# Bulk prefill of the DRAM table h1_table from x on the sync queue, with its own semaphore and a matching wait before the ScalarE table stores

A Trainium2 kernel in raw Bass, reviewed for correctness before it was run.

## The reference

~~~python
import numpy as np
import jax
import jax.numpy as jnp
def _softmax(x, axis=-1):
    return jax.nn.softmax(x, axis=axis)
def _gelu(x):
    return jax.nn.gelu(x, approximate=True)
def _silu(x):
    return jax.nn.silu(x)
def _sigmoid(x):
    return jax.nn.sigmoid(x)
def _layernorm(x, axis=-1, eps=1e-05):
    m = jnp.mean(x, axis=axis, keepdims=True)
    v = jnp.var(x, axis=axis, keepdims=True)
    return (x - m) / jnp.sqrt(v + eps)
def _scatter_add(tgt, idx, src, axis=0):
    return tgt.at[idx].add(src)
def _segment_sum(src, seg, n):
    return jax.ops.segment_sum(src, seg, n)
kernel_name = 'mk_adj_preln_d2_adj_r2_5b7474'
def setup_inputs(seed: int=0):
    np.random.seed(seed)
    _w = jnp.asarray
    def _rec_inputs():
        import jax
        import jax.numpy as jnp
        _gk = jax.random.key(seed)
        x = -0.000929 + 1 * jax.random.normal(jax.random.fold_in(_gk, 1), (4096, 128), jnp.float32)
        _w = (1.0 + jnp.arange(4096, dtype=jnp.float32)) ** (-0.5)
        _w = _w / _w.mean()
        _pij = jnp.clip(0.000976562 * _w[:, None] * _w[None, :], 0.0, 1.0)
        _a = jax.random.uniform(jax.random.fold_in(_gk, 2), (4096, 4096)) < _pij
        adj = _a.astype(jnp.int32)
        return (x, adj)
    x, adj = _rec_inputs()
    def _L0_gnn_setup():
        import jax, jax.numpy as jnp
        import numpy as np
        NEG_INF = -9000000000000000.0
        ALPHA = 0.2
        key = jax.random.key(seed)
        k1, k2, k3, k4 = jax.random.split(key, 4)
        N, F_IN, H, D = (4096, 128, 4, 32)
        h = jax.random.normal(k1, (N, F_IN), dtype=jnp.float32)
        adj = jax.random.randint(k2, (N, N), 0, 2, dtype=jnp.int32)
        W = jax.random.normal(k3, (F_IN, H * D), dtype=jnp.float32) * (1.0 / np.sqrt(F_IN))
        a = jax.random.normal(k4, (1, H, 2 * D), dtype=jnp.float32)
        return {'h': h, 'adj': adj, 'W': W, 'a': a}
    _L0_gnn_all = _L0_gnn_setup()
    _L0_gnn_in = {k: v for k, v in _L0_gnn_all.items() if k in ('W', 'a')}
    del _L0_gnn_all
    def _L1_gnn_setup():
        import jax, jax.numpy as jnp
        import numpy as np
        from jax import lax
        N = 4096
        D = 128
        CHUNK = 128
        key = jax.random.key(seed)
        k1, k2 = jax.random.split(key)
        x = jax.random.normal(k1, (N, D), dtype=jnp.float32)
        adj = jax.random.randint(k2, (N, N), 0, 2, dtype=jnp.int32)
        return {'x': x, 'adj': adj}
    _L1_gnn_all = _L1_gnn_setup()
    _L1_gnn_in = {k: v for k, v in _L1_gnn_all.items() if k in ()}
    del _L1_gnn_all
    return {'x': x, 'adj': adj, 'L0_gnn_W': _L0_gnn_in['W'], 'L0_gnn_a': _L0_gnn_in['a']}
def reference(x, adj, L0_gnn_W, L0_gnn_a):
    import jax
    import jax.numpy as jnp
    def _L0_gnn_ref(h, adj, W, a):
        import jax, jax.numpy as jnp
        import numpy as np
        NEG_INF = -9000000000000000.0
        ALPHA = 0.2
        N = h.shape[0]
        H = a.shape[1]
        D = a.shape[2] // 2
        Wh = (h @ W).reshape(N, H, D)
        a_src = a[0, :, :D]
        a_dst = a[0, :, D:]
        s_src = jnp.einsum('nhd,hd->nh', Wh, a_src)
        s_dst = jnp.einsum('nhd,hd->nh', Wh, a_dst)
        e = s_src[:, None, :] + s_dst[None, :, :]
        e = jnp.where(e >= 0, e, ALPHA * e)
        e = jnp.where(adj[:, :, None] > 0, e, NEG_INF)
        attention = jax.nn.softmax(e, axis=1)
        h_prime = jnp.einsum('ijh,jhd->ihd', attention, Wh)
        return jax.nn.elu(h_prime.reshape(N, H * D))
    def _L1_gnn_ref(x, adj):
        import jax, jax.numpy as jnp
        import numpy as np
        from jax import lax
        N = 4096
        D = 128
        CHUNK = 128
        n, d = x.shape
        neg = jnp.finfo(x.dtype).min
        adj_chunks = adj.reshape(n // CHUNK, CHUNK, n)
        def step(carry, a):
            mask = a != 0
            masked = jnp.where(mask[:, :, None], x[None, :, :], neg)
            m = jnp.max(masked, axis=1)
            has_nbr = jnp.any(mask, axis=1)
            out = jnp.where(has_nbr[:, None], m, jnp.zeros((), x.dtype))
            return (carry, out)
        _, out = lax.scan(step, None, adj_chunks)
        return out.reshape(n, d)
    h = jnp.maximum(_layernorm(x, axis=-1), 0.0)
    x = x + _L0_gnn_ref(h, adj, L0_gnn_W, L0_gnn_a)
    h = jnp.maximum(_layernorm(x, axis=-1), 0.0)
    x = x + _L1_gnn_ref(h, adj)
    return x
_drawn_inputs = setup_inputs
def setup_inputs(seed=0):
    import zlib
    import numpy as np
    out = dict(_drawn_inputs(seed))
    spreads = {}
    factors = {}
    for name, (base, spread) in spreads.items():
        noise = np.random.default_rng([zlib.crc32(name.encode()), seed]).standard_normal(out[name].shape)
        drawn = base * np.exp(spread * noise) if base else spread * noise
        out[name] = jnp.asarray(drawn.astype(out[name].dtype))
    for name, factor in factors.items():
        out[name] = (out[name] * factor).astype(out[name].dtype)
    return out
~~~

## The kernel before

This version passed the check below.

Parts that the change does not touch are left out, as marked.

~~~python
import itertools
from contextlib import ExitStack
import concourse.bass as bass
from concourse import mybir
F32 = mybir.dt.float32
I32 = mybir.dt.int32
I16 = mybir.dt.int16
BF16 = mybir.dt.bfloat16
F16 = mybir.dt.float16
ALU = mybir.AluOpType
ACT = mybir.ActivationFunctionType
AX = mybir.AxisListType.X
P = 128
ALPHA = 0.2
NEG_INF = -9000000000000000.0
EPS = 1e-05
class Chain:
    def __init__(self, eng, sem, base=0):
        self.eng, self.sem, self.base, self.n = eng, sem, base, 0
    def step(self, ins):
        self.n += 1
        ins.then_inc(self.sem, 1)
        self.eng.wait_ge(self.sem, self.base + self.n)
def general_path(nc, x, adj, W, a, out):
    N, D = x.shape
    H = a.shape[1]
    HD = a.shape[2] // 2
    T = N // P
    TG = 4
    NGRP = T // TG
    WX = D + 2 * H
    x_v = x.rearrange("(t p) d -> p t d", p=P)
    out_v = out.rearrange("(t p) d -> p t d", p=P)
    with ExitStack() as top:
        def sb(name, shape, dt=F32):
            return top.enter_context(nc.sbuf_tensor(name, shape, dt))
        ps = top.enter_context(nc.psum_tensor("ps", [P, 8, 512], F32))
# ... lines 38 to 58 left out
        def layernorm(tag, load_x):
            with ExitStack() as ctx:
                def sem(name):
                    return ctx.enter_context(nc.semaphore(f"{tag}_{name}"))
# ... lines 63 to 81 left out
                G = 8
                NC_ = T // G
# ... lines 84 to 162 left out
        def dense_attention():
            with ExitStack() as ctx:
                def sem(name):
                    return ctx.enter_context(nc.semaphore(f"g0_{name}"))
# ... lines 167 to 170 left out
                C = T // 4
                STEPS = 2 + H * 6 + 4
# ... lines 173 to 243 left out
        def dense_max():
            with ExitStack() as ctx:
                def sem(name):
                    return ctx.enter_context(nc.semaphore(f"g1_{name}"))
                NB = 4
# ... lines 249 to 288 left out
FAR = 10 * P
STRIPS = 8
RESIDUES = [(16, 0, 4), (24, 4, 2), (28, 6, 2)]
# ... lines 292 to 319 left out
BITS = 8
BIG = 1e30
WORD = 2.0 ** -25
# ... lines 323 to 372 left out
def edge_path(nc, x, adj, W, a, out, top, missed):
    N, D = x.shape
    H = a.shape[1]
    HD = a.shape[2] // 2
    T = N // P
    WX = D + 2 * H
    C = N // BITS
    plan = Plan(T)
    RING = plan.ring
    NV, NB, NBT = plan.n, plan.blocks, plan.nb
    MAXB = max(g[5] for g in plan.units)
    NA = 6
    wh_table = nc.dram_tensor("wh_table", [N, WX], F32).ap()
    h1_table = nc.dram_tensor("h1_table", [N, D], F32).ap()
    def sb(name, shape, dt=F32):
        return top.enter_context(nc.sbuf_tensor(name, shape, dt))
    ps = top.enter_context(nc.psum_tensor("psf", [P, 8, 512], F32))
# ... lines 390 to 400 left out
    keep_table = nc.dram_tensor("keep_table", [NB, P], BF16).ap()
    EARLY = [plan.unit_block0[4], plan.unit_block0[6]]
    Q = 4
    EG = -(-EARLY[-1] // Q)
    early = adjt[:, :, :].rearrange("p a n -> p (a n)").bitcast(F32)[:, NB * P // 2:NB * P // 2 + EG * Q * P].rearrange("p (b d) -> p b d", d=P)
    early_in = [top.enter_context(nc.semaphore(f"early_in{g}")) for g in range(EG)]
    def edge_attention():
      with ExitStack() as ctx:
        def sbl(name, shape, dt=F32):
            return ctx.enter_context(nc.sbuf_tensor(name, shape, dt))
        def sem(name):
            return ctx.enter_context(nc.semaphore(name))
        U = max(len(b) for b in plan.batches)
        XW = max(len(b) * (plan.wide(k) + plan.third(k, H)) for k, b in enumerate(plan.batches))
        SK = max(sum(u[5] for u in b) * b[0][3] for b in plan.batches)
        UK = max(len(b) * b[0][3] for b in plan.batches)
        SIZE = max(plan.size)
        Rm = sbl("Rm", [P, RING, P], BF16)
        OQ = sbl("OQ", [P, RING, P])
        G = sbl("G", [P, RING, WX])
        near = sbl("near", [P, SIZE * P], F16)
        iota2 = sbl("iota2", [P, MAXB * P], I16)
        slots = sbl("slots", [P, 32], I16)
        hn = G[:, 0:T, 0:D]
        whsum = G[:, 40:44, 0:D]
        hTb = OQ[:, 0:8, :]
        whx = OQ[:, 24:24 + -(-T * WX // P), :].rearrange("p a b -> p (a b)")[:, 0:T * WX].rearrange("p (t w) -> p t w", w=WX)
        tri = sbl("tri", [P, P])
        packw = sbl("packw", [P, BITS, P], F16)
        keepT = sbl("keepT", [P, 2, P], BF16)
        ones_b = sbl("ones_b", [1, P], F16)
        cnum = sbl("cnum", [1, C], F16)
        avg = sbl("avg", [P, P])
        maskk = sbl("maskk", [P, BITS], I32)
        qpos = sbl("qpos", [P, MAXB])
        rown = sbl("rown", [P, 1])
        X = sbl("X", [P, 2, XW])
        Xb = sbl("Xb", [P, 2, XW], BF16)
        s3 = sbl("s3", [P, 3, T, H], BF16)
        s3b = sbl("s3b", [P, U, H], BF16)
        wd = sbl("wd", [P, plan.word_room])
        wi = sbl("wi", [P, UK], I32)
        cand = sbl("cand", [P, UK * BITS], I32)
        valid = sbl("valid", [P, 3, UK])
        mid = sbl("mid", [P, U])
        per_n = sbl("per_n", [P, U])
        part = sbl("part", [P, max(len(b) * b[0][4] for b in plan.batches)])
        place = sbl("place", [P, max(plan.size[k] * max(1, plan.steps(k)) for k in range(plan.nb))])
        slot_q = sbl("slot_q", [P, SIZE])
        eq = sbl("eq", [P, 2, SK], BF16)
        sq = sbl("sq", [P, RING, H])
        jq = sbl("jq", [P, 3, SIZE])
        e = sbl("e", [P, 24, H])
        SCANNED = max(plan.size[2:])
        HALO = 32
        LINE = P + 2 * HALO
        assert max(b[0][3] for b in plan.batches[2:]) <= HALO and SCANNED * H <= P
        ee = sbl("ee", [P, 2, SCANNED + 2, H])
        ends = sbl("ends", [P, 2, 2, SCANNED + 2, H], BF16)
        stops = sbl("stops", [SCANNED * H, 2, 2 * LINE], BF16)
        upto = sbl("upto", [SCANNED * H, LINE])
        mline = sbl("mline", [SCANNED * H, LINE])
        dq = sbl("dq", [P, RING, H])
        E2 = sbl("E2", [P, SK * H])
        em = sbl("em", [P, UK, H])
        prod = E2[:, 0:SK]
        wsel = sbl("wsel", [P, max(len(b) * b[0][3] for b in plan.batches if 8 * b[0][4] > b[0][3])])
        mv = sbl("mv", [P, 8, H])
        mrow = sbl("mrow", [P, U, H])
        mrem = sbl("mrem", [P, U, H])
        m3 = sbl("m3", [P, 2, U, 3, H], BF16)
        sums = sbl("sums", [P, T])
        high = sbl("high", [P, NB])
        totals = sbl("totals", [P, 4])
        none = sbl("none", [P, T])
        ag = sbl("ag", [P, 2, U, D + H])
        den = sbl("den", [P, U, H])
        hp = sbl("hp_f", [P, U, D])
        ex = sbl("ex", [P, U, D])
        dnone = sbl("dnone", [P, U, P], BF16)
        h1b = sbl("h1b", [P, U, D])
        mwh = sbl("mwh", [P, D + H])
        mwh3 = sbl("mwh3", [P, 3, D + H], BF16)
        stats = sbl("stats", [P, 8, 6])
        agg = sbl("agg", [P, T, 2])
        veps = sbl("veps", [P, T])
        rstd = sbl("rstd", [P, T])
        half = sbl("half", [P, T])
        bias = sbl("bias", [P, T])
        wx = OQ[:, 12:14, :].rearrange("p a b -> p (a b)")[:, 0:WX]
        abc = OQ[:, 8:10, :].rearrange("p a b -> p (a b)")
        wa = OQ[:, 10:12, :].rearrange("p a b -> p (a b)").rearrange("p (h s d) -> p h s d", h=H, s=2)
        w_in, x_in = sem("w_in"), [sem(f"x_in{c}") for c in range(4)]
        adj_in = [sem(f"adj_in{b}") for b in range(NA)]
        packed, words_used, words_summed = sem("packed"), sem("words_used"), sem("words_summed")
        consts, pchain, chain = sem("consts"), sem("pchain"), sem("chain")
        packw_ready, wx_ready = sem("packw_ready"), sem("wx_ready")
        var0_ready, rstd0_ready, c0_ready = sem("var0_ready"), sem("rstd0_ready"), sem("c0_ready")
        tr0_done, hT_ready, mm0_done, whx_ready = sem("tr0_done"), sem("hT_ready"), sem("mm0_done"), sem("whx_ready")
        wh_stored, ident_ready, summed, c0_pool = sem("wh_stored"), sem("ident_ready"), sem("summed"), sem("c0_pool")
        mean_done, mean_ready, s_copied = sem("mean_done"), sem("mean_ready"), sem("s_copied")
        mean_split = sem("mean_split")
        x_ready, off_done, r_ready, xb_ready = sem("x_ready"), sem("off_done"), sem("r_ready"), sem("xb_ready")
        mid_ready, near_ready = sem("mid_ready"), sem("near_ready")
        none_ready, dnone_ready = sem("none_ready"), sem("dnone_ready")
        sel_read, sel_done, oqt_done, oq_ready, idx_ready = sem("sel_read"), sem("sel_done"), sem("oqt_done"), sem("oq_ready"), sem("idx_ready")
        gathered = [sem(f"gathered{b}") for b in range(2)]
        e2_ready, rowe_done, max_ready, mback_done = sem("e2_ready"), sem("rowe_done"), sem("max_ready"), sem("mback_done")
        lr_ready, lines_done, ends_ready, mline_ready, mline_done = (sem("lr_ready"), sem("lines_done"), sem("ends_ready"),
                                                                     sem("mline_ready"), sem("mline_done"))
        d_ready, p_ready, g_ready, agg_done = sem("d_ready"), sem("p_ready"), sem("g_ready"), sem("agg_done")
        ag_ready = sem("ag_ready")
        keep_ready, keep_turned, keep_copied, keep_stored, flags_in = (sem("keep_ready"), sem("keep_turned"), sem("keep_copied"),
                                                                       sem("keep_stored"), sem("flags_in"))
        hp_ready, ex_ready, var1_ready, rstd1_ready = sem("hp_ready"), sem("ex_ready"), sem("var1_ready"), sem("rstd1_ready")
        h1_ready, h1_stored, h1_late = sem("h1_ready"), sem("h1_stored"), [sem("h1_late0"), sem("h1_late1")]
        above_mean, last_h1_ready = sem("above_mean"), sem("last_h1_ready")
        block = ctx.enter_context(nc.Block("edges0"))
        oq_n = [0]
        for k in range(NBT):
            oq_n.append(oq_n[-1] + -(-plan.size[k] // 8) + (k >= 2))
        gat_need, tot = [], [0, 0]
        for k in range(NBT):
            tot[k % 2] += 16 * plan.size[k]
            gat_need.append(tot[k % 2])
        NWH = sum(len(tile_rows(wh_table, t, t + 4)) for t in range(0, T, 4))
        POINTS = 4
        FLAGS = [(0, plan.block0[NBT - 2]), (plan.block0[NBT - 2], NB)]
        POOL_LN = T // 8 - 1
        NCONST = 1 + BITS + 8 + 1
        def h1_pieces(f):
            return tile_rows(h1_table, plan.tiles(f)[0], plan.tiles(f)[-1] + 1) if plan.tiles(f) else []
        h1_count = lambda f: 16 * sum(len(h1_pieces(j)) for j in range(1, f + 1))
        TAKE = [1, 4, 4, 3, 3, 4, 4, 3, 3]
        TAKE += [T - 1 - sum(TAKE)]
        def taken(k, j):
            if k < 0:
                return plan.last[0] + 1
            part = (TAKE[k] * (j + 1) // POINTS if k else TAKE[0] if j >= 0 else 0) if k < len(TAKE) else 0
            tiles = sum(TAKE[:k]) + part
            return plan.last[min(tiles, T - 1)] + 1
        def words_done(k, j):
            return max([t for t in range(T) if plan.last[t] < taken(k, j)], default=-1)
        def words_free(k, j):
            return min(words_done(k, j) + 2, T - 1)
        assert all(taken(k, POINTS - 1) >= plan.unit0[k + 1] + len(plan.batches[k + 1]) for k in range(NBT - 1))
        @block.sync
        def _(sp):
            sp.dma_start(wx[:, 0:D], W).then_inc(w_in, 16)
            sp.dma_start(abc[:, :], a.rearrange("o h k -> o (h k)").broadcast_to([P, 2 * D])).then_inc(w_in, 16)
            def load_adj(m):
                if m >= NA:
                    sp.wait_ge(packed, (m - NA) // 2 + 1)
                t, c = m // 2, (m % 2) * (N // 2)
                (_, rows), = tile_rows(adj[:, c:c + N // 2], t, t + 1)
                sp.dma_start(adjt[:, m % NA, :], rows).then_inc(adj_in[m % NA], 16)
            for c in range(4):
                for ts, rows in tile_rows(x, c * T // 4, (c + 1) * T // 4):
                    sp.dma_start(xs[:, ts, :], rows).then_inc(x_in[c], 16)
                if c in (1, 2):
                    load_adj(c - 1)
            for m in range(2, 2 * T):
                load_adj(m)
            sp.wait_ge(packed, T)
            line = keep_table.rearrange("(o n) e -> o (n e)", o=1)
            loads = 0
            for f, (lo, hi) in enumerate(FLAGS):
                sp.wait_ge(keep_copied, f + 1)
                sp.dma_start(keep_table[lo:hi, :], keepT[0:hi - lo, f, :]).then_inc(keep_stored, 16)
                sp.wait_ge(keep_stored, 16 * (f + 1))
                for c in range(lo, hi, 30):
                    d = min(c + 30, hi)
                    sp.dma_start(flags[:, c * P:d * P], line[:, c * P:d * P].broadcast_to([P, (d - c) * P])).then_inc(flags_in, 16)
                    loads += 1
            sp.wait_ge(flags_in, 16 * loads)
        @block.gpsimd
        def _(pool):
            ch = Chain(pool, pchain)
            ch.step(nc.gpsimd.memset(ident[:, :], 0.0))
            nc.gpsimd.affine_select(out=ident[:, :], in_=ident[:, :], compare_op=ALU.not_equal, fill=1.0,
                                    base=0, pattern=[[-1, P]], channel_multiplier=1).then_inc(ident_ready, 1)
            nc.gpsimd.memset(half[:, :], -0.5).then_inc(consts, 1)
            for k in range(BITS):
                nc.gpsimd.memset(maskk[:, k:k + 1], (1 << (9 + k)) + C - 1).then_inc(consts, 1)
            ch.step(nc.gpsimd.iota(cnum[:, :], pattern=[[1, C]], base=0, channel_multiplier=0,
                                   allow_small_or_imprecise_dtypes=True))
            nc.gpsimd.tensor_scalar(cnum[:, :], cnum[:, :], 2.0 ** -12, None, ALU.mult).then_inc(consts, 1)
            nc.gpsimd.memset(ones_b[:, :], 2.0 ** -13).then_inc(consts, 1)
            nc.gpsimd.iota(qpos[:, :], pattern=[[P, MAXB]], base=0, channel_multiplier=1,
                           allow_small_or_imprecise_dtypes=True).then_inc(consts, 1)
            nc.gpsimd.iota(iota[:, :], pattern=[[1, P]], base=1, channel_multiplier=0,
                           allow_small_or_imprecise_dtypes=True).then_inc(consts, 1)
            nc.gpsimd.iota(iota2[:, :], pattern=[[2, MAXB * P]], base=1, channel_multiplier=0,
                           allow_small_or_imprecise_dtypes=True).then_inc(consts, 1)
            nc.gpsimd.iota(slots[:, :], pattern=[[1, 32]], base=0, channel_multiplier=0,
                           allow_small_or_imprecise_dtypes=True).then_inc(consts, 1)
            nc.gpsimd.iota(rown[:, :], pattern=[[0, 1]], base=1, channel_multiplier=1,
                           allow_small_or_imprecise_dtypes=True).then_inc(consts, 1)
            nc.gpsimd.memset(avg[:, :], 1.0 / N).then_inc(consts, 1)
            ch.step(nc.gpsimd.memset(tri[:, :], 1.0))
            ch.step(nc.gpsimd.affine_select(out=tri[:, :], in_=tri[:, :], compare_op=ALU.is_ge, fill=0.0,
                                            base=0, pattern=[[1, P]], channel_multiplier=-1))
            nc.gpsimd.affine_select(out=tri[:, :], in_=tri[:, :], compare_op=ALU.not_equal, fill=0.5,
                                    base=0, pattern=[[1, P]], channel_multiplier=-1).then_inc(consts, 1)
            pool.wait_ge(consts, NCONST)
            for c in range(4):
                g = slice(c * T // 4, (c + 1) * T // 4)
                pool.wait_ge(var0_ready, c + 1)
                for t in range(c * T // 4, c * T // 4 + POOL_LN):
                    last = nc.gpsimd.tensor_scalar(hn[:, t, :], xs[:, t, :], agg[:, t, 0:1], 0.0, ALU.subtract, ALU.max)
                last.then_inc(c0_pool, 1)
                nc.gpsimd.tensor_tensor(rstd[:, g], veps[:, g], half[:, g], ALU.pow).then_inc(rstd0_ready, 1)
            for g in range(1, T // 4):
                pool.wait_ge(whx_ready, 4 * g + 4)
                nc.gpsimd.tensor_tensor(whsum, whx[:, 0:4, 0:D] if g == 1 else whsum, whx[:, 4 * g:4 * g + 4, 0:D], ALU.add
                                        ).then_inc(summed, 1)
                pool.wait_ge(summed, g)
            pool.wait_ge(wh_stored, 16 * NWH)
            def roots(f):
                tl = plan.tiles(f)
                if tl:
                    pool.wait_ge(var1_ready, 2 * f)
                    g = slice(tl[0], tl[-1] + 1)
                    ch.step(nc.gpsimd.tensor_tensor(rstd[:, g], veps[:, g], half[:, g], ALU.pow))
                    nc.gpsimd.tensor_tensor(bias[:, g], bias[:, g], rstd[:, g], ALU.mult).then_inc(rstd1_ready, 1)
            for k in range(NBT):
                roots(k - 3)
                pool.wait_ge(idx_ready, k + 1)
                if plan.free_after[k] >= 0:
                    pool.wait_ge(agg_done, plan.tiles(plan.free_after[k])[-1] + 1)
                few = plan.size[k] <= 12
                for b in range(plan.size[k]):
                    n = plan.block0[k] + b
                    if b == 8 and k == 1 or b == 9 and k == 2 or b == (5 if few else 7) and 2 < k < NBT - 1:
                        pool.wait_ge(off_done, k + 2)
                    if b == 5 and k == NBT - 1:
                        pool.wait_ge(lines_done, k - 2)
                    if b == (9 if few else 12) and 2 < k < NBT - 1:
                        pool.wait_ge(sel_done, k + 2)
                    if b == 8 and k == NBT - 1:
                        roots(NBT - 3)
                    pool.indirect_dma_start(G[:, plan.at[k] + b, :], None, wh_table,
                                            bass.IndirectOffsetOnAxis(ap=idx[:, n:n + 1], axis=0)
                                            ).then_inc(gathered[k % 2], 16)
            def early_lines(lo, hi):
                for n in range(lo, hi):
                    pool.indirect_dma_start(early[:, n, :], None, h1_table,
                                            bass.IndirectOffsetOnAxis(ap=idx[:, n:n + 1], axis=0)).then_inc(early_in[n // Q], 16)
            pool.wait_ge(packed, T)
            pool.wait_ge(h1_stored, h1_count(NBT - 3))
            early_lines(0, 4)
            roots(NBT - 2)
            early_lines(4, EARLY[0])
            pool.wait_ge(h1_late[0], 16 * len(h1_pieces(NBT - 2)))
            early_lines(EARLY[0], EARLY[1] - 4)
            roots(NBT - 1)
            early_lines(EARLY[1] - 4, EARLY[1])
        @block.scalar
        def _(act):
            def sum_words(t):
                act.wait_ge(words_used, plan.last[t] + 1)
                nc.scalar.activation(ps[:, t % 2, :], ps[:, t % 2, :], ACT.Copy, accum_out=sums[:, t:t + 1]).then_inc(words_summed, 1)
            def wh_out(g):
                act.wait_ge(mm0_done, g + 1)
                if g % 2 == 0:
                    act.wait_ge(rstd0_ready, g // 2 + 1)
                for k in range(4):
                    t = 4 * g + k
                    w = ps[:, 2 + 2 * (g % 2) + k // 2, (k % 2) * WX:(k % 2 + 1) * WX]
                    nc.scalar.activation(whx[:, t, :], w, ACT.Copy, scale=rstd[:, t:t + 1]).then_inc(whx_ready, 1)
            def store_wh(g):
                act.wait_ge(whx_ready, 4 * g + 4)
                for ts, rows in tile_rows(wh_table, 4 * g, 4 * g + 4):
                    act.dma_start(rows, whx[:, ts, :]).then_inc(wh_stored, 16)
            for g in range(T // 4 + 1):
                if g < T // 4:
                    act.wait_ge(tr0_done, g + 1)
                    if g >= 2:
                        act.wait_ge(mm0_done, g - 1)
                    nc.scalar.copy(hTb[:, 4 * (g % 2):4 * (g % 2) + 4, :], ps[:, 6 + g % 2, :].rearrange("p (k q) -> p k q", k=4)
                                   ).then_inc(hT_ready, 1)
                if g >= 1:
                    wh_out(g - 1)
                if g >= 2:
                    store_wh(g - 2)
            store_wh(T // 4 - 1)
            summed_to = -1
            def sum_words_to(last):
                nonlocal summed_to
                while summed_to < min(last, T - 1):
                    summed_to += 1
                    sum_words(summed_to)
            def diagonals(k):
                tl = plan.tiles(k)
                if tl:
                    act.wait_ge(none_ready, k)
                    if k > 1:
                        act.wait_ge(agg_done, tl[0])
                for j, t in enumerate(tl):
                    nc.scalar.activation(dnone[:, j, :], identb[:, :], ACT.Copy, scale=none[:, t:t + 1]).then_inc(dnone_ready, 1)
            def distances(k):
                for u in range(len(plan.batches[k])):
                    at, B = plan.off[k][u] * P, plan.batches[k][u][5]
                    act.wait_ge(mid_ready, k + 1)
                    if k:
                        act.wait_ge(r_ready, plan.unit0[k])
                    nc.scalar.activation(near[:, at:at + B * P], iota2[:, 0:B * P], ACT.Abs, bias=mid[:, u:u + 1],
                                         scale=per_n[:, u:u + 1]).then_inc(near_ready, 1)
            def one_hots(k):
                for j in range(0, plan.size[k], 8):
                    nb = min(8, plan.size[k] - j)
                    act.wait_ge(oqt_done, oq_n[k] + j // 8 + 1)
                    if k == 0 and j == 0:
                        act.wait_ge(s_copied, 1)
                    nc.scalar.copy(OQ[:, plan.at[k] + j:plan.at[k] + j + nb, :],
                                   ps[:, 5 - 2 * ((oq_n[k] + j // 8) % 2), :].bitcast(BF16)[:, 0:nb * P].rearrange("p (b q) -> p b q", q=P)
                                   ).then_inc(oq_ready, 1)
            def stops_out(k):
                if k >= 2:
                    n, R = oq_n[k + 1] - 1, plan.size[k] * H
                    act.wait_ge(oqt_done, n + 1)
                    if k >= 4:
                        act.wait_ge(mline_ready, k - 3)
                    nc.scalar.activation(stops[0:R, k % 2, :].rearrange("p (f c) -> p f c", f=2),
                                         ps[0:R, 5 - 2 * (n % 2), :].bitcast(BF16)[:, 0:6 * P].rearrange("p (f c) -> p f c", f=2)[:, :, P - HALO:2 * P + HALO],
                                         ACT.Copy, scale=-BIG).then_inc(oq_ready, 1)
            def exponentials(k):
                for j in plan.whole(k):
                    act.wait_ge(d_ready, j + 1)
                    bl = slice(plan.at[j], plan.at[j] + plan.size[j])
                    nc.scalar.activation(G[:, bl, D:D + H], dq[:, bl, :], ACT.Exp).then_inc(p_ready, 1)
            def elus(k):
                tl = plan.tiles(k)
                if tl:
                    act.wait_ge(hp_ready, k)
                    nc.scalar.activation(ex[:, 0:len(tl), :], hp[:, 0:len(tl), :], ACT.Exp).then_inc(ex_ready, 1)
            def sums_out(k):
                for j, t in enumerate(plan.tiles(k)):
                    act.wait_ge(agg_done, t + 1)
                    if k - 2 >= 1:
                        act.wait_ge(hp_ready, k - 2)
                    nc.scalar.copy(ag[:, k % 2, j, :], ps[:, 6 + t % 2, 0:D + H]).then_inc(ag_ready, 1)
            def h1_out(f):
                tl = plan.tiles(f)
                if tl:
                    act.wait_ge(rstd1_ready, f)
                    if f == NBT - 1:
                        rows_h = E2[:, 0:len(tl) * D].rearrange("p (t d) -> p t d", d=D)
                    else:
                        rows_h = h1b[:, 0:len(tl), :]
                        if f >= 2:
                            act.wait_ge(h1_stored, h1_count(f - 1))
                    for j, t in enumerate(tl):
                        if f == NBT - 1:
                            if j < len(tl) // 2:
                                act.wait_ge(above_mean, j + 1)
                                nc.scalar.activation(rows_h[:, j, :], rows_h[:, j, :], ACT.Copy, scale=rstd[:, t:t + 1]).then_inc(last_h1_ready, 1)
                        else:
                            nc.scalar.activation(rows_h[:, j, :], xs[:, t, :], ACT.Relu, bias=bias[:, t:t + 1],
                                                 scale=rstd[:, t:t + 1]).then_inc(h1_ready, 1)
                    if f == NBT - 1:
                        act.wait_ge(last_h1_ready, len(tl))
                    else:
                        act.wait_ge(h1_ready, tl[-1] + 1)
                    stored = h1_stored if f <= NBT - 3 else h1_late[f - (NBT - 2)]
                    for ts, rows in h1_pieces(f):
                        act.dma_start(rows, rows_h[:, ts.start - tl[0]:ts.stop - tl[0], :]).then_inc(stored, 16)
            sum_words_to(words_done(-1, POINTS - 1))
            for k in range(NBT + 1):
                if k in (NBT - 1, NBT):
                    f = k - NBT + 1
                    act.wait_ge(keep_turned, f + 1)
                    nb = FLAGS[f][1] - FLAGS[f][0]
                    nc.scalar.copy(keepT[0:nb, f, :], ps[0:nb, 0, :].bitcast(BF16)[:, f * P:(f + 1) * P]).then_inc(keep_copied, 1)
                if k < NBT:
                    distances(k)
                elus(k - 3)
                diagonals(k - 2)
                sum_words_to(words_done(k, 0))
                exponentials(k - 2)
                if k < NBT:
                    one_hots(k)
                sum_words_to(words_done(k, 1))
                if k == 1:
                    act.wait_ge(wh_stored, 16 * NWH)
                    act.wait_ge(mean_done, 1)
                    nc.scalar.copy(mwh[:, 0:D], ps[:, 7, 0:D]).then_inc(mean_ready, 1)
                sum_words_to(words_done(k, 2))
                if k == NBT:
                    h1_out(k - 3)
                sums_out(k - 2)
                if k < NBT:
                    stops_out(k)
                sum_words_to(words_done(k, 3))
                if k < NBT:
                    h1_out(k - 3)
            elus(NBT - 2)
            exponentials(NBT - 1)
            diagonals(NBT - 1)
            h1_out(NBT - 2)
            sums_out(NBT - 1)
            elus(NBT - 1)
            h1_out(NBT - 1)
            for f in (NBT - 2, NBT - 1):
                act.wait_ge(h1_late[f - (NBT - 2)], 16 * len(h1_pieces(f)))
        @block.tensor
        def _(pe):
            def pack(t):
                if t >= 2:
                    pe.wait_ge(words_summed, t - 1)
                o = ps[:, t % 2, :]
                for k in range(BITS):
                    m = 2 * t + k // 4
                    if k % 4 == 0:
                        pe.wait_ge(adj_in[m % NA], 16 * (m // NA + 1))
                    bits = adjt[:, m % NA, (k % 4) * C:(k % 4 + 1) * C].bitcast(F16).rearrange("p (c h) -> p c h", h=2)[:, :, 0]
                    nc.tensor.matmul(o, packw[:, k, :], bits, start=(k == 0), stop=False)
                nc.tensor.matmul(o, ones_b[:, :], cnum[:, :], start=False, stop=True).then_inc(packed, 1)
            def means():
                pe.wait_ge(summed, T // 4 - 1)
                for k in range(4):
                    last = nc.tensor.matmul(ps[:, 7, 0:D], avg[:, :], whsum[:, k, :], start=(k == 0), stop=(k == 3))
                last.then_inc(mean_done, 1)
            pe.wait_ge(ident_ready, 1)
            pe.wait_ge(wx_ready, 2)
            for g in range(T // 4 + 1):
                if g < T // 4:
                    if g % 2 == 0:
                        pe.wait_ge(c0_ready, g // 2 + 1)
                        pe.wait_ge(c0_pool, g // 2 + 1)
                    if g >= 2:
                        pe.wait_ge(hT_ready, g - 1)
                    for k in range(4):
                        last = nc.tensor.transpose(ps[:, 6 + g % 2, k * P:(k + 1) * P], hn[:, 4 * g + k, :], ident[:, :])
                    last.then_inc(tr0_done, 1)
                if g >= 1:
                    m = g - 1
                    pe.wait_ge(hT_ready, m + 1)
                    if m >= 2:
                        pe.wait_ge(whx_ready, 4 * (m - 1))
                    for k in range(4):
                        last = nc.tensor.matmul(ps[:, 2 + 2 * (m % 2) + k // 2, (k % 2) * WX:(k % 2 + 1) * WX],
                                                hTb[:, 4 * (m % 2) + k, :], wx[:, :], start=True, stop=True)
                    last.then_inc(mm0_done, 1)
                if g == 2:
                    pe.wait_ge(consts, NCONST)
# ... lines 847 to 863 left out
            def max_back(k):
                if 2 <= k < NBT:
                    R = plan.size[k] * H
# ... lines 867 to 879 left out
            def select(k):
                W_, two = plan.wide(k), plan.third(k, H)
                WT = W_ + two
# ... lines 883 to 922 left out
            def score_lines(k):
                S = plan.size[k]
# ... lines 925 to 990 left out
        def _(dve):
            ch = Chain(dve, chain)
            step = ch.step
            V = nc.vector
# ... lines 995 to 1052 left out
            def extract(k):
# ... lines 1054 to 1084 left out
                M = sublist(batch[0])
# ... lines 1086 to 1204 left out
            def line_ends(k):
                S = plan.size[k]
# ... lines 1207 to 1210 left out
            def scores(k):
                K, S = plan.batches[k][0][3], plan.size[k]
# ... lines 1213 to 1225 left out
            def maxima(k):
# ... lines 1227 to 1231 left out
                if k >= 2:
                    R = plan.size[k] * H
# ... lines 1234 to 1259 left out
            def less_max(k):
                if k >= 2:
                    S = plan.size[k]
# ... lines 1263 to 1269 left out
                for j in plan.whole(k):
                    S = plan.size[j]
# ... lines 1272 to 1395 left out
    def edge_max():
      with ExitStack() as ctx:
        def sbl(name, shape, dt=F32):
            return ctx.enter_context(nc.sbuf_tensor(name, shape, dt))
        def sem(name):
            return ctx.enter_context(nc.semaphore(name))
        NG = 6
        BACK = (3, 4, 7)
        SIZES = [Q] * ((NB - 6) // Q) + [Q // 2] * ((NB - 2 - (NB - 6) // Q * Q) // 2)
        SIZES += [1] * (NB - sum(SIZES))
        GROUPS = [(sum(SIZES[:g]), w) for g, w in enumerate(SIZES)]
        assert sum(SIZES) == NB and max(SIZES) == Q and SIZES[0:EG] == [Q] * EG
        GROUP_OF = [g for g, w in enumerate(SIZES) for _ in range(w)]
# ... lines 1409 to 1411 left out
        S = sbl("S", [P, 3, Q * P])
        Sb = sbl("Sb", [P, 3, Q * P])
        OL = sbl("OL", [P, 3, Q, P])
# ... lines 1415 to 1421 left out
        LASTB = {plan.unit_block0[i] + plan.units[i][5] - 1: i for i in range(NV)}
        FIRSTB = {plan.unit_block0[i]: i for i in range(NV)}
# ... lines 1424 to 1429 left out
        ENDS = sorted(set(LASTB) | {n0 + w - 1 for n0, w in GROUPS})
        ends_to = lambda m: ENDS.index(m) + 1
        UNIT_OF = [max(v for v in range(NV) if plan.unit_block0[v] <= m) for m in range(NB)]
        @block.gpsimd
        def _(pool):
            for g, (n0, w) in enumerate(GROUPS):
                if g >= EG + NG:
                    pool.wait_ge(tr_done, g - NG + 1)
                for q in range(max(0, EARLY[-1] - n0), w):
                    pool.indirect_dma_start(line_of(g, q), None, h1_table,
                                            bass.IndirectOffsetOnAxis(ap=idx[:, n0 + q:n0 + q + 1], axis=0)).then_inc(line_in(g), 16)
        @block.scalar
# ... lines 1442 to 1482 left out
        def _(dve):
            V = nc.vector
# ... lines 1485 to 1543 left out
def gnn_kernel(nc, x, adj, W, a, out):
    with ExitStack() as kept:
        missed = kept.enter_context(nc.sbuf_tensor("missed", [P, 4], F32))
# ... lines 1547 to 1551 left out
_INS = ['x', 'adj', 'L0_gnn_W', 'L0_gnn_a']
_OUTS = [((4096, 128), 'float32')]
def kernel(**inputs):
# ... lines 1555 to 1560 left out
    for name in _INS:
        a = _np.ascontiguousarray(inputs[name])
        arrays[f"in_{name}_dram"] = a
        args.append(nc.dram_tensor(f"in_{name}_dram", a.shape, _mybir.dt.from_np(a.dtype), kind="ExternalInput").ap())
    for i, (shape, dtype) in enumerate(_OUTS):
        dt = _mybir.dt.from_np(_np.dtype(dtype))
        args.append(nc.dram_tensor(f"out_{i}_dram", shape, dt, kind="ExternalOutput").ap())
# ... lines 1568 to 1572 left out
~~~

## The change

The change fills the whole DRAM table `h1_table` with the rows of `x` in one large DRAM-to-DRAM copy, queued on the sync engine behind the adjacency loads so that it does not delay them. The second-layer rows computed later are stored over it. A new semaphore, `strips_ready`, makes the scalar engine hold its first table stores until the bulk copy has landed, so the final contents are still the normalised rows.

~~~diff
--- before.py
+++ after.py
@@ -513,8 +513,9 @@
         keep_ready, keep_turned, keep_copied, keep_stored, flags_in = (sem("keep_ready"), sem("keep_turned"), sem("keep_copied"),
                                                                        sem("keep_stored"), sem("flags_in"))
         hp_ready, ex_ready, var1_ready, rstd1_ready = sem("hp_ready"), sem("ex_ready"), sem("var1_ready"), sem("rstd1_ready")
         h1_ready, h1_stored, h1_late = sem("h1_ready"), sem("h1_stored"), [sem("h1_late0"), sem("h1_late1")]
+        strips_ready = sem("strips_ready")
         above_mean, last_h1_ready = sem("above_mean"), sem("last_h1_ready")
         block = ctx.enter_context(nc.Block("edges0"))
         oq_n = [0]
         for k in range(NBT):
@@ -560,8 +561,9 @@
                 if c in (1, 2):
                     load_adj(c - 1)
             for m in range(2, 2 * T):
                 load_adj(m)
+            sp.dma_start(h1_table, x).then_inc(strips_ready, 16)
             sp.wait_ge(packed, T)
             line = keep_table.rearrange("(o n) e -> o (n e)", o=1)
             loads = 0
             for f, (lo, hi) in enumerate(FLAGS):
@@ -747,8 +749,10 @@
                     if f == NBT - 1:
                         rows_h = E2[:, 0:len(tl) * D].rearrange("p (t d) -> p t d", d=D)
                     else:
                         rows_h = h1b[:, 0:len(tl), :]
+                        if f >= 1:
+                            act.wait_ge(strips_ready, 16)
                         if f >= 2:
                             act.wait_ge(h1_stored, h1_count(f - 1))
                     for j, t in enumerate(tl):
                         if f == NBT - 1:
~~~

## The check

The check is the build for the chip, then a run in the instruction-level simulator with its race detector on. The run must end, and the outputs must be finite and agree with the reference within bounds. The ways it can end:

A. it passes
B. a data race: two accesses to the same memory (SBUF, PSUM or DRAM) that nothing orders, a PSUM bank conflict among them
C. a semaphore race: a wait that different increments can meet, or an increment or clear that is not ordered with a wait and can change what the wait sees
D. deadlock or hang: instructions wait on each other for ever, whether the build finds the cycle, the simulator stops, or the run times out
E. NaN or inf turns up in an output or on the way
F. wrong values: finite, but they differ from the reference by more than the check allows
G. a read of memory that was never written or still holds another tile's data, or an access out of bounds
H. the build refuses the kernel: no space, an operand or instruction that the hardware rules do not allow, or a check of the builder such as low-precision accumulation
I. the chip stops the program with an error

## The review, before the run

**What the change touches.** It adds one DRAM write of `h1_table` on the SP queue, one semaphore, and one wait on the scalar queue. No SBUF, PSUM, operand or arithmetic changes.

**DRAM ordering of `h1_table`.** The new writer is `sp.dma_start(h1_table, x).then_inc(strips_ready, 16)`. The other writers are the `h1_pieces(f)` stores in `h1_out`. The wait sits before the stores for every `1 <= f < NBT - 1`. The last `f` skips it, but runs later on the same in-order queue. Readers (`early_lines` and the gathers of `edge_max`) come behind waits on `h1_stored` and `h1_late`, which only rise after those stores. If the copy lands, nothing races and every row is overwritten.

**Semaphore value.** There is one DMA with increment 16 and the wait is for 16. No other increment uses the name, so no semaphore race is possible.

**Shapes and build.** `x` and `h1_table` are both [4096, 128] fp32 with no cast, so an SP copy is legal. One more semaphore stays below the 256 on the core, of which some are reserved.

**Where the copy is issued.** This place deserves the least trust. SP runs in order, and the copy stands after `for m in range(2, 2 * T): load_adj(m)`. With T = 32 and NA = 6, `load_adj(m)` first does `sp.wait_ge(packed, (m - NA) // 2 + 1)`. The last load, m = 63, needs `packed` >= 29. The copy therefore cannot be issued until PE has packed tiles 0 to 28.

**What packing needs.** `pack(t)` does `pe.wait_ge(words_summed, t - 1)`. `words_summed` is raised by `sum_words(t)` on the scalar engine, once per tile, since PSUM banks 0 and 1 alternate. So `packed` can lead the scalar engine's summed tiles by at most two.

**Where the scalar engine first waits.** In its main loop `h1_out(k - 3)` runs at the end of trip k, so `h1_out(1)` runs at k = 4. The waits `rstd1_ready, f`, `hp_ready, k` and `none_ready, k` count one event per batch from 1, and `h1_count` starts at j = 1. Batch 1 is therefore the first with finished tiles.

Before that call the loop has run `sum_words_to(words_done(4, 3))`. `TAKE` begins 1, 4, 4, 3, 3, and `taken(4, 3)` uses all five, giving 15 tiles past tile 0. `plan.last` is hidden, but per-unit buffers such as `hp` and `dnone` are indexed by tile. That suggests a unit belongs to one tile; if `last` also rises with t, `words_done(4, 3)` is 15. Tiles 0 to 15 are summed and `words_summed` is 16.

**The cycle.**
- The scalar engine waits at `act.wait_ge(strips_ready, 16)` with `words_summed` = 16.
- PE can finish `pack(17)`, which needs 16, so `packed` = 18. `pack(18)` needs 17 and blocks.
- SP passes m = 41, which needs 18. At m = 42 it needs 19 and blocks, with 21 more loads and the copy behind it.
- `sum_words(16)` is the instruction that would free PE. It comes in trip k = 5 of the scalar engine, behind the blocked wait.

Extra slack does not help. The wait would be satisfiable only if `packed` could reach 29 without further scalar work, which needs `sum_words(26)`. The schedule reaches that at trip k = 7, that is f = 4. Any finished tile in batches 1 to 3 closes the cycle. The version before had no dependence of `h1_out(1)`, `h1_out(2)` or `h1_out(3)` on SP finishing its loads.

**Other outcomes.** The copy never starts, so it cannot race, produce wrong values or leave NaN before the stop. The adjacency ring and the PSUM banks keep their existing waits. Passing would require no tiles to finish in batches 1 to 3, which contradicts the per-batch counts.

Chances: A 3%, B 2%, C 0.5%, D 92%, E 0.5%, F 0.5%, G 0.5%, H 0.5%, I 0.5%.

Forecast: D

## The result

The version deadlocked.

~~~text
DeadlockException: Deadlock detected!
simulate(): machine quiescent with 42 timeline(s) still parked — deadlock:
  core 0 I-1053: parked on SemWait { wait: SyncWait { sync_type: semaphore, id: 181, ant_name: Some("strips_ready"), wait_mode: sem_ge_imm, wait_value: Some(16), wait_reg: None }, receive_overhead_ns: 8 }
  core 0 I-1055: parked on DeviceAcquire { device: Engine { engine: Activation, component: WAIT_STAGE }, role: OTHER, parts: DeviceParts { mask: 65535, mode: 0 } }
  core 0 I-142: parked on SemWait { wait: SyncWait { sync_type: semaphore, id: 116, ant_name: Some("packed"), wait_mode: sem_ge_imm, wait_value: Some(19), wait_reg: None }, receive_overhead_ns: 0 }
  core 0 I-2195: parked on DeviceAcquire { device: Engine { engine: PE, component: WAIT_STAGE }, role: OTHER, parts: DeviceParts { mask: 65535, mode: 0 } }
  core 0 I-2195: parked on SemWait { wait: SyncWait { sync_type: semaphore, id: 141, ant_name: Some("r_ready"), wait_mode: sem_ge_imm, wait_value: Some(15), wait_reg: None }, receive_overhead_ns: 29 }
  core 0 I-2196: parked on DeviceAcquire { device: Engine { engine: PE, component: WAIT_STAGE }, role: OTHER, parts: DeviceParts { mask: 65535, mode: 0 } }
  core 0 I-2197: parked on DeviceAcquire { device: Engine { engine: PE, component: WAIT_STAGE }, role: OTHER, parts: DeviceParts { mask: 65535, mode: 0 } }
  core 0 I-2198: parked on DeviceAcquire { device: Engine { engine: PE, component: WAIT_STAGE }, role: OTHER, parts: DeviceParts { mask: 65535, mode: 0 } }
  core 0 I-2199: parked on DeviceAcquire { device: Engine { engine: PE, component: WAIT_STAGE }, role: OTHER, parts: DeviceParts { mask: 65535, mode: 0 } }
  core 0 I-2200: parked on DeviceAcquire { device: Engine { engine: PE, component: WAIT_STAGE }, role: OTHER, parts: DeviceParts { mask: 65535, mode: 0 } }
  core 0 I-2201: parked on DeviceAcquire { device: Engine { engine: PE, component: WAIT_STAGE }, role: OTHER, parts: DeviceParts { mask: 65535, mode: 0 } }
  core 0 I-2202: parked on DeviceAcquire { device: Engine { engine: PE, component: WAIT_STAGE }, role: OTHER, parts: DeviceParts { mask: 65535, mode: 0 } }
  core 0 I-2209: parked on DeviceAcquire { device: Engine { engine: PE, component: WAIT_STA
~~~

## The repair

A later version passed the same check. Against the failing version:

~~~diff
--- before.py
+++ after.py
@@ -508,35 +508,37 @@
         e2_ready, rowe_done, max_ready, mback_done = sem("e2_ready"), sem("rowe_done"), sem("max_ready"), sem("mback_done")
         lr_ready, lines_done, ends_ready, mline_ready, mline_done = (sem("lr_ready"), sem("lines_done"), sem("ends_ready"),
                                                                      sem("mline_ready"), sem("mline_done"))
         d_ready, p_ready, g_ready, agg_done = sem("d_ready"), sem("p_ready"), sem("g_ready"), sem("agg_done")
         ag_ready = sem("ag_ready")
         keep_ready, keep_turned, keep_copied, keep_stored, flags_in = (sem("keep_ready"), sem("keep_turned"), sem("keep_copied"),
                                                                        sem("keep_stored"), sem("flags_in"))
         hp_ready, ex_ready, var1_ready, rstd1_ready = sem("hp_ready"), sem("ex_ready"), sem("var1_ready"), sem("rstd1_ready")
         h1_ready, h1_stored, h1_late = sem("h1_ready"), sem("h1_stored"), [sem("h1_late0"), sem("h1_late1")]
-        strips_ready = sem("strips_ready")
+        filled = sem("filled")
         above_mean, last_h1_ready = sem("above_mean"), sem("last_h1_ready")
         block = ctx.enter_context(nc.Block("edges0"))
         oq_n = [0]
         for k in range(NBT):
             oq_n.append(oq_n[-1] + -(-plan.size[k] // 8) + (k >= 2))
         gat_need, tot = [], [0, 0]
         for k in range(NBT):
             tot[k % 2] += 16 * plan.size[k]
             gat_need.append(tot[k % 2])
         NWH = sum(len(tile_rows(wh_table, t, t + 4)) for t in range(0, T, 4))
         POINTS = 4
         FLAGS = [(0, plan.block0[NBT - 2]), (plan.block0[NBT - 2], NB)]
         POOL_LN = T // 8 - 1
         NCONST = 1 + BITS + 8 + 1
         def h1_pieces(f):
             return tile_rows(h1_table, plan.tiles(f)[0], plan.tiles(f)[-1] + 1) if plan.tiles(f) else []
+        LATE = plan.tiles(NBT - 2)[0]
+        NFILL = 16 * len(tile_rows(x, LATE, T))
         h1_count = lambda f: 16 * sum(len(h1_pieces(j)) for j in range(1, f + 1))
         TAKE = [1, 4, 4, 3, 3, 4, 4, 3, 3]
         TAKE += [T - 1 - sum(TAKE)]
         def taken(k, j):
             if k < 0:
                 return plan.last[0] + 1
             part = (TAKE[k] * (j + 1) // POINTS if k else TAKE[0] if j >= 0 else 0) if k < len(TAKE) else 0
             tiles = sum(TAKE[:k]) + part
             return plan.last[min(tiles, T - 1)] + 1
@@ -556,19 +558,20 @@
                 (_, rows), = tile_rows(adj[:, c:c + N // 2], t, t + 1)
                 sp.dma_start(adjt[:, m % NA, :], rows).then_inc(adj_in[m % NA], 16)
             for c in range(4):
                 for ts, rows in tile_rows(x, c * T // 4, (c + 1) * T // 4):
                     sp.dma_start(xs[:, ts, :], rows).then_inc(x_in[c], 16)
                 if c in (1, 2):
                     load_adj(c - 1)
             for m in range(2, 2 * T):
                 load_adj(m)
-            sp.dma_start(h1_table, x).then_inc(strips_ready, 16)
+            for (_, to), (_, rows) in zip(tile_rows(h1_table, LATE, T), tile_rows(x, LATE, T)):
+                sp.dma_start(to, rows).then_inc(filled, 16)
             sp.wait_ge(packed, T)
             line = keep_table.rearrange("(o n) e -> o (n e)", o=1)
             loads = 0
             for f, (lo, hi) in enumerate(FLAGS):
                 sp.wait_ge(keep_copied, f + 1)
                 sp.dma_start(keep_table[lo:hi, :], keepT[0:hi - lo, f, :]).then_inc(keep_stored, 16)
                 sp.wait_ge(keep_stored, 16 * (f + 1))
                 for c in range(lo, hi, 30):
                     d = min(c + 30, hi)
@@ -643,18 +646,19 @@
                         roots(NBT - 3)
                     pool.indirect_dma_start(G[:, plan.at[k] + b, :], None, wh_table,
                                             bass.IndirectOffsetOnAxis(ap=idx[:, n:n + 1], axis=0)
                                             ).then_inc(gathered[k % 2], 16)
             def early_lines(lo, hi):
                 for n in range(lo, hi):
                     pool.indirect_dma_start(early[:, n, :], None, h1_table,
                                             bass.IndirectOffsetOnAxis(ap=idx[:, n:n + 1], axis=0)).then_inc(early_in[n // Q], 16)
             pool.wait_ge(packed, T)
+            pool.wait_ge(filled, NFILL)
             pool.wait_ge(h1_stored, h1_count(NBT - 3))
             early_lines(0, 4)
             roots(NBT - 2)
             early_lines(4, EARLY[0])
             pool.wait_ge(h1_late[0], 16 * len(h1_pieces(NBT - 2)))
             early_lines(EARLY[0], EARLY[1] - 4)
             roots(NBT - 1)
             early_lines(EARLY[1] - 4, EARLY[1])
         @block.scalar
@@ -741,23 +745,24 @@
                     act.wait_ge(agg_done, t + 1)
                     if k - 2 >= 1:
                         act.wait_ge(hp_ready, k - 2)
                     nc.scalar.copy(ag[:, k % 2, j, :], ps[:, 6 + t % 2, 0:D + H]).then_inc(ag_ready, 1)
             def h1_out(f):
                 tl = plan.tiles(f)
                 if tl:
                     act.wait_ge(rstd1_ready, f)
                     if f == NBT - 1:
+                        act.wait_ge(filled, NFILL)
                         rows_h = E2[:, 0:len(tl) * D].rearrange("p (t d) -> p t d", d=D)
                     else:
                         rows_h = h1b[:, 0:len(tl), :]
-                        if f >= 1:
-                            act.wait_ge(strips_ready, 16)
+                        if tl[0] >= LATE:
+                            act.wait_ge(filled, NFILL)
                         if f >= 2:
                             act.wait_ge(h1_stored, h1_count(f - 1))
                     for j, t in enumerate(tl):
                         if f == NBT - 1:
                             if j < len(tl) // 2:
                                 act.wait_ge(above_mean, j + 1)
                                 nc.scalar.activation(rows_h[:, j, :], rows_h[:, j, :], ACT.Copy, scale=rstd[:, t:t + 1]).then_inc(last_h1_ready, 1)
                         else:
                             nc.scalar.activation(rows_h[:, j, :], xs[:, t, :], ACT.Relu, bias=bias[:, t:t + 1],
~~~

## Which parts matter

Each of these was run through the same check:

- only the part of the repair at lines 534 to 534 (from `h1_count = lambda f: 16 * sum(len(h1_pieces(j)) for j in range(1, f + `) of the failing version: deadlocked, as before
- the repair without its part at lines 652 to 652 (from `pool.wait_ge(h1_stored, h1_count(NBT - 3))`) of the failing version: passed the check
- the repair without its part at lines 750 to 750 (from `rows_h = E2[:, 0:len(tl) * D].rearrange("p (t d) -> p t d", d=D)`) of the failing version: passed the check

## Why

**The lines.** The fault is a pair. On SP, `sp.dma_start(h1_table, x).then_inc(strips_ready, 16)` stands after the loop `for m in range(2, 2 * T):`. On ScalarE, `act.wait_ge(strips_ready, 16)` stands in `h1_out` for every `f >= 1` below `NBT - 1`, starting from the middle of the trip loop. ScalarE's later instructions are needed before SP can reach the copy.

**Arithmetic on SP.** With T = 32 and `NA` = 6, `load_adj(m)` waits for `packed >= (m - NA) // 2 + 1`. The tool shows `packed` awaited at 19 by I-142; it does not name the engine, but the low id and the value fit SP's load m = 42. SP has passed m = 41, which needs 18, so `packed` is exactly 18. Loads 42 to 63 and then the copy are behind that wait. Load 63 needs `packed >= 29`.

**Arithmetic on ScalarE.** `pack(28)`, which makes `packed` 29, waits for `words_summed >= 27`, that is for `sum_words(26)`. If `plan.last` rises with the tile number (`Plan` is left out), `TAKE` puts `sum_words(26)` at the last point of trip 7. That is just before `h1_out(4)`. A wait in `h1_out(1)`, `(2)` or `(3)` therefore comes too early.

**The stop.** `pack(17)` has finished, so `sum_words(15)` has run. By `TAKE` that is the last point of trip 4, and `h1_out(1)` follows in the same trip. In order:
- ScalarE stands at `strips_ready >= 16`; the increment belongs to a copy that SP has not issued.
- SP stands at `packed >= 19`, ahead of that copy.
- PE stands at `r_ready >= 15`, in code that is left out.

The lines that raise `r_ready` are also left out. `distances(k)` waits on `r_ready` before it rewrites `near`. This suggests that `r_ready` counts units whose `near` has been consumed, and in the printed code only ScalarE's `distances` writes `near`. That would close the cycle on ScalarE. Even without it, if the blocked wait is the one in `h1_out(1)`, `sum_words(16)`, and so `pack(18)`, is behind it.

**What the repair does.** The copy stays in its place behind the adjacency loads. It now covers only the rows of tiles from `LATE = plan.tiles(NBT - 2)[0]` on, in pieces whose increments add up to `NFILL`. The wait becomes `if tl[0] >= LATE:`, so for the non-last batches it falls on `h1_out(NBT - 2)`. That call stands after the whole trip loop, behind every `sum_words_to` and `distances` call. Earlier stores write rows of tiles below `LATE`, which the fill no longer touches, so they need no wait.

This is a cure: the ordering that overlapping writes need is kept, and the cycle is gone. Moving the wait while still copying the whole table would let the copy land over rows already stored (not run). Narrowing the copy while keeping the wait at `f >= 1` would, by the arithmetic, still hang (not run).

**What the runs decide.** The definitions of `LATE` and `NFILL` alone still deadlock. With the Pool wait at `early_lines` dropped alone, the check still passed. It also passed with the wait in the `f == NBT - 1` branch dropped alone; there `h1_out(NBT - 2)` has already waited on the same in-order queue. The new name `filled` matters only as a name. That leaves the narrowed copy and the moved wait; neither was run alone.

**Not settled.** The list is cut off, so VectorE's place is unseen. The message does not print which `f` blocked; 18 packed tiles fit `f` = 1. Why the Pool wait is unneeded for this check is not shown.

## On a chip

It would hang on a chip as well: SP never issues the copy, so `strips_ready` never moves and ScalarE waits for ever. This rests on the order of the code and on the Trainium skill's "Debugging Trainium Hangs", which gives unsatisfiable semaphore waits as a usual cause of kernel hangs; no chip run is shown.

## The review in hindsight

The review was right. The deciding step was to count what SP must get through before the copy ("The last load, m = 63, needs `packed` >= 29"), and then to place ScalarE's wait in trip 4, behind tile 15. Its figures of 18 packed tiles and a stop at m = 42 agree with the tool's wait for 19.

One link differs. The review says "`pack(18)` needs 17 and blocks", but the tool shows PE parked on `r_ready >= 15`. That wait is in lines left out, so it could not be read. However, the printed `words_free`, `words_done` plus 2, hinted that packing is metered out between PE's other work, so PE's next wait need not be one for `words_summed`. The claim that `sum_words(16)` "would free PE" was therefore too narrow. More of ScalarE's work lies behind the blocked wait, and the letter does not depend on which piece PE misses first.

## What to carry to other kernels

When a DMA is appended to an in-order queue, list every wait ahead of it there, work out the largest value awaited, and trace who raises it. An engine that waits for that DMA must already have issued all of its own work that those waits depend on, directly or through other engines. If only part of a buffer needs the early write, narrowing the write can let the wait move to the accesses that overlap that part, and each of those, readers included, must still be checked for ordering; the repaired version, which narrowed the write and moved the wait, passed.
